# A change to a kernel

A Trainium2 kernel in Tile for eight cores. Each change is traced through the code before it is run; then its result is given, and at the end why.

## The inputs

From the reference program:

~~~python
kernel_name = 'mk_conv_preact_d1_conv_nchw128_13a5b9'
~~~

The reference program's inputs, by name, type and shape, before any split over the cores:

~~~text
x: bfloat16 [2, 128, 256, 256]
L0_conv_D: bfloat16 [1, 128]
L0_conv_A_re0: bfloat16 [128, 64]
L0_conv_A_im0: bfloat16 [128, 64]
L0_conv_C_re0: bfloat16 [2, 128, 64]
L0_conv_C_im0: bfloat16 [2, 128, 64]
L0_conv_log_dt0: bfloat16 [128]
L0_conv_A_re1: bfloat16 [128, 64]
L0_conv_A_im1: bfloat16 [128, 64]
L0_conv_C_re1: bfloat16 [2, 128, 64]
L0_conv_C_im1: bfloat16 [2, 128, 64]
L0_conv_log_dt1: bfloat16 [128]
~~~

## The kernel

This version passes the check below.

~~~python
import math
import concourse.bass as bass
from concourse import mybir
from concourse.kernels.custom_comms.operand import get_peer_info
from concourse.libnrt import PhysicalAddress, logical_to_physical_core_id
BF = mybir.dt.bfloat16
F32 = mybir.dt.float32
I32 = mybir.dt.int32
A = mybir.AluOpType
ACTF = mybir.ActivationFunctionType
MAGIC = float(1.5 * 2**23)
PI2 = 2.0 * math.pi
S = 3
NCH = 8
FIRST = (1, 1, 2)
def input_shard_spec():
    ch = ("core_a", "core_b", "hbm")
    spec = {"x": (None, ch, None, None), "L0_conv_D": (None, ch)}
    for k in "01":
        spec["L0_conv_A_re" + k] = (ch, None)
        spec["L0_conv_A_im" + k] = (ch, None)
        spec["L0_conv_C_re" + k] = (None, ch, None)
        spec["L0_conv_C_im" + k] = (None, ch, None)
        spec["L0_conv_log_dt" + k] = (ch,)
    return spec
def pieces(k):
    sizes = FIRST if k == 0 else (4,)
    lo = 0
    for n in sizes:
        yield lo, lo + n
        lo += n
def rev(ap, start, count):
    return bass.AP(ap.tensor, ap.offset + start * ap.ap[1][0], [list(ap.ap[0]), [-ap.ap[1][0], count]])
def bc(ap, dims):
    return bass.AP(ap.tensor, ap.offset, [list(ap.ap[0])] + [list(d) for d in dims])
def kernel(tc, ins, outs):
    nc = tc.nc
    out = outs[0]
    ins = {n: h[tuple(slice(None) for _ in h.shape)] for n, h in ins.items()}
    x = ins["x"]
    ov = out.rearrange("b c (p q) w -> p b c (q w)", p=128)
    xv = x.rearrange("b c (p q) w -> p b c (q w)", p=128)
    with (
        tc.sbuf_pool(name="const", bufs=1) as cp,
        tc.sbuf_pool(name="prep", bufs=1) as pp,
        tc.sbuf_pool(name="work", bufs=3) as wp,
        tc.tile_pool(name="scr", bufs=1, space=bass.MemoryType.DRAM) as dp,
        tc.psum_pool(name="psp", bufs=1) as psp,
        tc.psum_pool(name="pst", bufs=2) as pst,
        tc.psum_pool(name="psw", bufs=1) as psw,
        tc.psum_pool(name="psz", bufs=2) as psz,
        tc.psum_pool(name="psy", bufs=2) as psy,
    ):
        X = [cp.tile([128, 4, 512], BF, name=f"X{k}") for k in range(NCH)]
        O = [cp.tile([128, 4, 512], BF, name=f"O{k}") for k in range(NCH)]
        R = cp.tile([128, 7, S, 4, 512], BF, name="R")
        V_, S_, P_, G_ = nc.vector, nc.scalar, nc.tensor, nc.gpsimd
        nf = len(FIRST)
        TG = [None] + [cp.tile([128, 8, 257], BF, name=f"TG{g}") for g in range(1, 4)]
        away = cp.tile([8, 512], BF, name="away")
        shared = tc.collective(
            replica_groups=[list(range(8))],
            shared_outs=[R[:]] + [t[:] for t in TG[1:] + [away]],
            sems=7 * (S + nf - 1) + S + 6,
        )
        cc = shared.__enter__()
        order = tc.manual_schedule(
            engines={
                mybir.EngineType.PE,
                mybir.EngineType.DVE,
                mybir.EngineType.Activation,
                mybir.EngineType.SP,
                mybir.EngineType.Pool,
            }
        )
        order.__enter__()
        S_.preload_act_table(ACTF.Exp)
        idle = cp.tile([128, 256], BF, name="idle")
        V_.memset(idle[:], 0.0)
        ident = cp.tile([64, 64], BF, name="ident")
        V_.memset(ident[:], 0.0)
        li = cp.tile([128, 40], I32, name="li")
        spare = psw.tile([128, 256], F32, name="spare")
        def warm(n):
            for _ in range(n):
                P_.matmul(spare[:], idle[:, 0:128], idle[:], start=True, stop=True)
        pA = cp.tile([16, 2, 2, 64], BF, name="pA")
        pC = cp.tile([32, 2, 2, 64], BF, name="pC")
        ldt = cp.tile([128, 2, 16], BF, name="ldt")
        Db = cp.tile([128, 16], BF, name="Db")
        def load_x(k, lo=0, hi=4, queue=nc.sync):
            g, b = k // 2, k % 2
            queue.dma_start(out=X[k][:, lo:hi], in_=xv[:, b, 4 * g + lo : 4 * g + hi])
        for k in range(2):
            nc.sync.dma_start(out=pA[:, 1, k], in_=ins[f"L0_conv_A_im{k}"])
            S_.dma_start(out=pA[:, 0, k], in_=ins[f"L0_conv_A_re{k}"])
        for k, queue in enumerate((nc.sync, G_)):
            queue.dma_start(out=ldt[:, k], in_=ins[f"L0_conv_log_dt{k}"].partition_broadcast(128))
        for j, k, queue in ((0, 0, S_), (1, 0, nc.sync), (0, 1, S_), (1, 1, G_)):
            queue.dma_start(
                out=pC[:, j, k], in_=ins[f"L0_conv_C_{'im' if j else 're'}{k}"].rearrange("d h n -> (d h) n")
            )
        G_.affine_select(
            out=ident[:], in_=ident[:], compare_op=A.not_equal, fill=1.0, base=0, pattern=[[-1, 64]], channel_multiplier=1
        )
        G_.iota(li[:, 0:8], pattern=[[32, 8]], base=0, channel_multiplier=0)
        G_.iota(li[:, 8:40], pattern=[[1, 32]], base=0, channel_multiplier=0)
        G_.dma_start(out=Db[:], in_=ins["L0_conv_D"].rearrange("o h -> (o h)").partition_broadcast(128))
        for k in range(5):
            load_x(k)
        power = cp.tile([128, 1], F32, name="power")
        V_.memset(power[:], -0.5)
        L = cp.tile([128, 40], F32, name="L")
        phi = cp.tile([128, 5], F32, name="phi")
        for half, vals in enumerate(((0.25, 0.5, 0.25, 0.25, 0.0), (0.5, -0.25, 0.0, 0.25, 0.0))):
            for j, v in enumerate(vals):
                V_.memset(phi[64 * half : 64 * half + 64, j : j + 1], v)
        ones = cp.tile([128, 128], F32, name="ones")
        V_.memset(ones[:], 1.0 / (128.0 * 2048.0))
        column = cp.tile([128, 1], BF, name="column")
        V_.memset(column[:], 1.0)
        V_.tensor_copy(L[:], li[:])
        PTA = pst.tile([128, 2, 4, 2, 4], F32, name="PTA", tag="tb")
        PTC = pst.tile([128, 4, 4, 2, 4], F32, name="PTC", tag="tb")
        halves = [slice(0, 64), slice(64, 128)]
        for rows in halves:
            for j in range(2):
                for k in range(2):
                    P_.matmul(PTA[rows, j, :, k, :], pA[:, j, k], ident[0:16, 0:16], start=True, stop=True)
        for rows in halves:
            for j in range(2):
                for k in range(2):
                    P_.matmul(PTC[rows, 2 * j : 2 * j + 2, :, k, :], pC[:, j, k], ident[0:32, 0:32], start=True, stop=True)
        warm(7)
        dt = cp.tile([128, 32], F32, name="dt")
        S_.activation(
            dt[:].rearrange("p (g k h) -> p k g h", g=4, k=2), ldt[:].rearrange("p k (g h) -> p k g h", g=4), ACTF.Exp
        )
        PA = cp.tile([128, 2, 32], F32, name="PA")
        PC = cp.tile([128, 4, 32], F32, name="PC")
        ar = cp.tile([128, 32], F32, name="ar")
        at = cp.tile([128, 32], F32, name="at")
        V_.tensor_copy(PA[:], PTA[:].rearrange("p j g k h -> p j (g k h)"))
        V_.tensor_tensor(ar[:], PA[:, 0], dt[:], A.mult)
        XE = [pp.tile([128, 8, 40], F32, name=f"xe{g}") for g in range(4)]
        SB = [pp.tile([128, 144 if g == 0 else 128], F32, name=f"sb{g}") for g in range(4)]
        SV = [pp.tile([128, 8, 32], F32, name=f"sv{g}") for g in range(4)]
        E1 = cp.tile([128, 32], F32, name="E1")
        S_.activation(E1[:], ar[:], ACTF.Exp)
        def amplitudes(g, engine):
            xl = XE[g]
            engine.tensor_tensor(xl[:], bc(ar[:, 8 * g :], [[1, 8], [0, 40]]), bc(L[:], [[0, 8], [1, 40]]), A.mult)
            S_.activation(xl[:], xl[:], ACTF.Exp)
        def phases(g):
            e8 = at[:, 8 * g :]
            n = 144 if g == 0 else 128
            ya = pp.tile([128, 8, 8], F32, name=f"ya{g}", tag="ya", bufs=2)
            ta = pp.tile([128, 144], F32, name=f"ta{g}", tag="ta", bufs=2)
            yb = pp.tile([128, 8, 32], F32, name=f"yb{g}", tag="yb", bufs=2)
            tv = yb[:].rearrange("p e b -> p (e b)")
            ra = pp.tile([128, 144], F32, name=f"ra{g}", tag="ra")
            rv = pp.tile([128, 256], F32, name=f"rv{g}", tag="rv")
            V_.tensor_tensor(ya[:], bc(e8, [[1, 8], [0, 8]]), bc(L[:], [[0, 8], [1, 8]]), A.mult)
            V_.tensor_tensor(yb[:], bc(e8, [[1, 8], [0, 32]]), bc(L[:, 8:40], [[0, 8], [1, 32]]), A.mult)
            V_.tensor_tensor(
                ta[:, 0:128].rearrange("p (v e a) -> p v e a", v=2, e=8),
                bc(ya[:], [[0, 2], [8, 8], [1, 8]]),
                bc(phi[:], [[1, 2], [0, 8], [0, 8]]),
                A.add,
            )
            if g == 0:
                one_step(ta[:, 128:144], 0, 8)
                V_.tensor_scalar(PC[:], PTC[:].rearrange("p j g k h -> p j (g k h)"), 2.0, None, A.mult)
            V_.tensor_scalar(tv, tv, phi[:, 2:3], None, A.add)
            V_.tensor_scalar(ra[:, 0:n], ta[:, 0:n], MAGIC, MAGIC, A.add, A.subtract)
            V_.tensor_scalar(rv[:], tv, MAGIC, MAGIC, A.add, A.subtract)
            V_.tensor_tensor(ra[:, 0:n], ta[:, 0:n], ra[:, 0:n], A.subtract)
            if g == 0:
                V_.reciprocal(inv[:, :, 0:8], inv[:, :, 0:8])
            V_.tensor_tensor(rv[:], tv, rv[:], A.subtract)
            S_.activation(SB[g][:], ra[:, 0:n], ACTF.Sin, scale=PI2)
            S_.activation(SV[g][:].rearrange("p e b -> p (e b)"), rv[:], ACTF.Sin, scale=PI2)
        def one_step(dst, lo, n):
            V_.tensor_tensor(
                dst.rearrange("p (v e) -> p v e", v=2),
                bc(at[:, lo:], [[0, 2], [1, n]]),
                bc(phi[:, 3:5], [[1, 2], [0, n]]),
                A.add,
            )
        V_.scalar_tensor_tensor(at[:], PA[:, 1], 1.0 / PI2, dt[:], A.mult, A.mult)
        amplitudes(0, G_)
        S_.preload_act_table(ACTF.Sin)
        def small(name, n=1):
            return cp.tile([128, n, 32], F32, name=name)
        sq, inv, wv, q1, q2, Gv = small("sq", 2), small("inv"), small("wv", 2), small("q1", 4), small("q2", 4), small("Gv", 4)
        ec, h1, h2 = sq, q1, q2
        K = small("K", 4)
        G_.tensor_tensor(sq[:], PA[:], PA[:], A.mult)
        G_.tensor_tensor(inv[:, 0], sq[:, 0], sq[:, 1], A.add)
        def ratios(lo, n):
            e = slice(lo, lo + n)
            G_.tensor_tensor(wv[:, :, e], PA[:, :, e], bc(inv[:, 0, lo:], [[0, 2], [1, n]]), A.mult)
            G_.tensor_tensor(q1[:, :, e], PC[:, :, e], bc(wv[:, 0, lo:], [[0, 4], [1, n]]), A.mult)
            G_.tensor_tensor(q2[:, :, e], PC[:, :, e], bc(wv[:, 1, lo:], [[0, 4], [1, n]]), A.mult)
            G_.tensor_tensor(Gv[:, 0:2, e], q1[:, 0:2, e], q2[:, 2:4, e], A.add)
            G_.tensor_tensor(Gv[:, 2:4, e], q1[:, 2:4, e], q2[:, 0:2, e], A.subtract)
        def step_factor(engine, lo, n, turn):
            e = slice(lo, lo + n)
            engine.tensor_tensor(
                ec[:, :, e], turn.rearrange("p (v e) -> p v e", v=2), bc(E1[:, lo:], [[0, 2], [1, n]]), A.mult
            )
            yield
            engine.tensor_scalar(ec[:, 0, e], ec[:, 0, e], 1.0, None, A.subtract)
            engine.tensor_tensor(h2[:, :, e], Gv[:, :, e], bc(ec[:, 1, lo:], [[0, 4], [1, n]]), A.mult)
            engine.tensor_tensor(h1[:, :, e], Gv[:, :, e], bc(ec[:, 0, lo:], [[0, 4], [1, n]]), A.mult)
            yield
            engine.tensor_tensor(K[:, 0:2, e], h1[:, 0:2, e], h2[:, 2:4, e], A.subtract)
            engine.tensor_tensor(K[:, 2:4, e], h1[:, 2:4, e], h2[:, 0:2, e], A.add)
            yield
        phases(0)
        ratios(0, 8)
        XN, ends = {}, {}
        def stats(k):
            g = k // 2
            mv = wp.tile([128, 2], F32, name=f"mv{k}", tag="mv")
            st = wp.tile([128, 4], F32, name=f"st{k}", tag="st")
            sc = wp.tile([128, 2, 4], F32, name=f"sc{k}", tag="sc")
            sp = psp.tile([128, 4], F32, name=f"sp{k}", tag="sp")
            XN[k] = wp.tile([128, 4, 512], BF, name=f"xn{k}", tag="xn", bufs=2)
            def squares():
                S_.activation(O[k][:], X[k][:], ACTF.Square, accum_out=mv[:, 1:2])
            def sums():
                for i in range(16):
                    c, w = divmod(i, 4)
                    P_.matmul(sp[:, 0:1], X[k][:, c, 128 * w : 128 * w + 128], column[:], start=i == 0, stop=i == 15)
                V_.tensor_copy(mv[:, 0:1], sp[:, 0:1])
            def total():
                P_.matmul(sp[:, 2:4], ones[:], mv[:], start=True, stop=True)
                V_.tensor_copy(st[:, 0:2], sp[:, 2:4])
                V_.tensor_tensor(st[:, 2:3], st[:, 0:1], st[:, 0:1], A.mult)
                V_.tensor_tensor(st[:, 3:4], st[:, 1:2], st[:, 2:3], A.subtract)
                V_.tensor_scalar(st[:, 3:4], st[:, 3:4], 0.0, 1e-5, A.max, A.add)
            def root():
                v, y, w = st[:, 3:4], st[:, 1:2], st[:, 2:3]
                if k < 2:
                    G_.tensor_tensor(y, v, power[:], A.pow)
                    return
                yi = y.bitcast(I32)
                V_.tensor_scalar(yi, v.bitcast(I32), 1, None, A.logical_shift_right)
                V_.tensor_scalar(yi, yi, -1, 0x5F3759DF, A.mult, A.add)
                for _ in range(3):
                    V_.scalar_tensor_tensor(w, y, v, y, A.mult, A.mult)
                    V_.tensor_scalar(w, w, -0.5, 1.5, A.mult, A.add)
                    V_.tensor_tensor(y, y, w, A.mult)
            def scales():
                V_.scalar_tensor_tensor(st[:, 2:3], st[:, 0:1], -1.0, st[:, 1:2], A.mult, A.mult)
                d4 = Db[:, 4 * g : 4 * g + 4]
                V_.tensor_scalar(sc[:, 0], d4, st[:, 1:2], 1.0, A.mult, A.add)
                V_.tensor_scalar(sc[:, 1], d4, st[:, 2:3], None, A.mult)
            def normal(c):
                cs = slice(c, c + 1) if k == 0 else slice(0, 4)
                V_.tensor_scalar(XN[k][:, cs], X[k][:, cs], st[:, 1:2], st[:, 2:3], A.mult, A.add)
            def skip(c):
                lo, hi = sc[:, 0, c : c + 1], sc[:, 1, c : c + 1]
                if k == 0:
                    V_.tensor_scalar(O[k][:, c], X[k][:, c], lo, hi, A.mult, A.add)
                    return
                S_.activation(O[k][:, c], X[k][:, c], ACTF.Identity, bias=hi, scale=lo)
            return dict(squares=squares, sums=sums, total=total, root=root, scales=scales, normal=normal, skip=skip)
        first = stats(0)
        first["squares"]()
        first["sums"]()
        def backwards(ap, n):
            return bass.AP(ap.tensor, ap.offset + n - 1, [list(ap.ap[0]), [-1, n]])
        KS = {}
        def taps(g):
            xe, sb, sv = XE[g], SB[g], SV[g]
            own = step_factor(V_, 0, 8, sb[:, 128:144]) if g == 0 else iter(())
            next(own, None)
            V_.tensor_tensor(
                sb[:, 0:128].rearrange("p (v e a) -> p v e a", v=2, e=8),
                sb[:, 0:128].rearrange("p (v e a) -> p v e a", v=2, e=8),
                bc(xe[:], [[0, 2], [40, 8], [1, 8]]),
                A.mult,
            )
            next(own, None)
            V_.tensor_tensor(sv[:], sv[:], xe[:, :, 8:40], A.mult)
            next(own, None)
            M = pp.tile([128, 2, 8, 8], F32, name=f"M{g}", tag="M", bufs=2)
            t = pp.tile([128, 2, 8, 8], F32, name=f"t{g}", tag="t", bufs=2)
            for c in range(2):
                for dst, part in ((M, 0), (t, 1)):
                    first, way = (7, -1) if c == 0 else (0, 1)
                    V_.tensor_tensor(
                        dst[:, c],
                        bc(K[:, 2 * part + c, 8 * g :], [[1, 8], [0, 8]]),
                        bc(sb[:, 64 * part + first :], [[8, 8], [way, 8]]),
                        A.mult,
                    )
            V_.tensor_tensor(M[:], M[:], t[:], A.add)
            yield
            KS[g] = pp.tile([8, 8, 2, 32], BF, name=f"ks{g}", tag="ks", bufs=2)
            kp = [pst.tile([8, 4, 2, 32], F32, name=f"kp{g}{v}", tag="tb") for v in range(2)]
            for e in range(8):
                P_.matmul(kp[e // 4][:, e % 4, 0], M[:, 0, e], backwards(sv[:, e], 32), start=True, stop=True)
                P_.matmul(kp[e // 4][:, e % 4, 1], M[:, 1, e], sv[:, e], start=True, stop=True)
            yield
            for v in range(2):
                S_.activation(KS[g][:].rearrange("a (h v) c b -> a v h c b", v=2)[:, v], kp[v][:], ACTF.Copy)
            yield
        T = {}
        def rows(scr, lo=0, n=4):
            return bass.AP(scr.tensor, scr.offset + 1024 * lo, [[2, 128], [512, 2 * n], [1, 257]])
        def flat(scr):
            return scr.rearrange("e (c a b) -> a e c b", c=2, a=8)
        def toeplitz(g):
            if g == 0:
                scr = dp.tile([8, 512], BF, name=f"scr{g}")
                nc.sync.dma_start(out=flat(scr[:]), in_=KS[g][:])
                yield
                for lo, n in ((0, 1), (1, 3)):
                    t = cp.tile([128, n, 2, 258], BF, name=f"T{g}{lo}")
                    for c in range(n):
                        T[4 * g + lo + c] = t[:, c, 0], t[:, c, 1]
                    nc.sync.dma_start(out=t[:].rearrange("p h v f -> p (h v) f")[:, :, 0:257], in_=rows(scr[:], lo, n))
                return
            scr = dp.tile([8, 512], BF, name=f"scr{g}")
            t = TG[g]
            for c in range(4):
                T[4 * g + c] = t[:, 2 * c], t[:, 2 * c + 1]
            spread = cp.tile([128, 8, 257], BF, name=f"spread{g}", tag="spread")
            there, back = cc.sems[7 * (S + nf - 1) + S + 2 * (g - 1) :][:2]
            for arm in tc.SwitchCoreId([mybir.EngineType.Pool, mybir.EngineType.SP], n=128):
                rank = arm.logical % 8
                base = arm.logical - rank
                def pa(r):
                    phys = logical_to_physical_core_id(base + r, arm.node_id_4, trn_type="TRN2")
                    return PhysicalAddress.from_phys(phys, node_id=arm.pa.node_id)
                def send(r, out, in_, sem):
                    to = get_peer_info(arm.pa, pa(r))
                    cc.remote_dma(
                        out,
                        in_,
                        remote_sem=sem,
                        pid=to.peer_pid,
                        routing_id=to.peer_routing_id,
                        dma_engine_mask=to.peer_dma_mask,
                    )
                def arrivals(r):
                    return get_peer_info(pa(r), arm.pa).peer_dma_mask.bit_count()
                if rank == 0:
                    send(g, away[:], KS[g][:].rearrange("a e c b -> a (e c b)"), there)
                    cc.wait_inc(back, arrivals(g), acquire=[t[:]])
                    continue
                G_.dma_start(out=flat(scr[:]), in_=KS[g][:])
                G_.dma_start(out=t[:], in_=rows(scr[:]))
                if rank == g:
                    cc.wait_inc(there, arrivals(0), acquire=[away[:]])
                    lent = dp.tile([8, 512], BF, name="lent")
                    G_.dma_start(out=flat(lent[:]), in_=away[:].rearrange("a (e c b) -> a e c b", e=8, c=2))
                    G_.dma_start(out=spread[:], in_=rows(lent[:]))
                    send(0, t[:].rearrange("p e f -> p (e f)"), spread[:].rearrange("p e f -> p (e f)"), back)
            yield
        def gather(k, which=range(nf)):
            def rsem(r, i):
                return cc.sems[(r - 1) * (S + nf - 1) + (k % S if i == 0 else S + i - 1)]
            credit = cc.sems[7 * (S + nf - 1) :][:S]
            b, g, s = k % 2, k // 2, k % S
            travel = [(i, lo, hi) for i, (lo, hi) in enumerate(pieces(k)) if i in which]
            def free(arm, pa, r, slot, **kw):
                to = get_peer_info(arm.pa, pa(r))
                cc.remote_sem_update(
                    credit[slot],
                    pid=to.peer_pid,
                    routing_id=to.peer_routing_id,
                    dma_engine_mask=to.peer_dma_mask & -to.peer_dma_mask,
                    **kw,
                )
            for arm in tc.SwitchCoreId([mybir.EngineType.Pool, mybir.EngineType.SP], n=128):
                rank = arm.logical % 8
                base = arm.logical - rank
                def pa(r):
                    phys = logical_to_physical_core_id(base + r, arm.node_id_4, trn_type="TRN2")
                    return PhysicalAddress.from_phys(phys, node_id=arm.pa.node_id)
                if rank == 0:
                    if k == 0 and 0 in which:
                        load_x(NCH - 1)
                        cc.wait_entry_barrier(synchronizes=[R[:]])
                    for i, lo, hi in travel:
                        nc.sync.dma_start(out=ov[:, b, 4 * g + lo : 4 * g + hi], in_=O[k][:, lo:hi])
                        for r in (1, 4, 5, 2, 6, 7, 3):
                            slot = R[:, r - 1, s, lo:hi]
                            n = get_peer_info(pa(r), arm.pa).peer_dma_mask.bit_count()
                            cc.wait_inc(rsem(r, i), n, acquire=[slot])
                            ch = 16 * r + 4 * g
                            nc.sync.dma_start(out=ov[:, b, ch + lo : ch + hi], in_=slot)
                    if 0 <= k - 1 < NCH - S:
                        free(arm, pa, 1, (k - 1) % S, release=[R[:, :, (k - 1) % S]])
                else:
                    to = get_peer_info(arm.pa, pa(0))
                    if k >= S:
                        cc.wait_inc(credit[s], 1, block_collective=True)
                        if rank == 1:
                            for r in range(2, 8):
                                free(arm, pa, r, s)
                    for i, lo, hi in travel:
                        cc.remote_dma(
                            R[:, rank - 1, s, lo:hi],
                            O[k][:, lo:hi],
                            remote_sem=rsem(rank, i),
                            pid=to.peer_pid,
                            routing_id=to.peer_routing_id,
                            dma_engine_mask=to.peer_dma_mask,
                        )
                    if k == 0 and 0 in which:
                        load_x(NCH - 1, queue=G_)
        def rows_pass(n):
            k, c = divmod(n, 4)
            t1, xi = T[4 * (k // 2) + c][0], XN[k][:, c]
            z = psz.tile([128, 2, 256], F32, name=f"z{n}", tag="z")
            for cq in range(2):
                for rq in range(2):
                    lhs = bass.AP(xi.tensor, xi.offset + 256 * rq + cq, [list(xi.ap[0]), [2, 128]])
                    P_.matmul(z[:, cq], lhs, rev(t1, 255 + rq, 256), start=rq == 0, stop=rq == 1)
            zs = wp.tile([128, 2, 256], BF, name=f"zs{n}", tag="zs")
            ends[2] = S_.activation(zs[:], z[:], ACTF.Copy)
            return zs
        def columns_pass(n, zs):
            k, c = divmod(n, 4)
            t2 = T[4 * (k // 2) + c][1]
            y = psy.tile([128, 2, 256], F32, name=f"y{n}", tag="y")
            for iq in range(2):
                for cq in range(2):
                    zi = zs[:, cq]
                    lhs = bass.AP(zi.tensor, zi.offset + iq, [list(zi.ap[0]), [2, 128]])
                    ends[1] = P_.matmul(y[:, iq], lhs, rev(t2, 255 + cq, 256), start=cq == 0, stop=cq == 1)
            ends[0] = V_.tensor_tensor(O[k][:, c], y[:].rearrange("p q w -> p (q w)"), O[k][:, c], A.add)
        def convs(k, between=None):
            held = None
            for c in range(4):
                n = 4 * k + c
                zs = rows_pass(n)
                if held:
                    columns_pass(*held)
                held = n, zs
                if n == 0:
                    columns_pass(*held)
                    held = None
                if between:
                    between(c)
            columns_pass(*held)
        warm(10)
        one = taps(0)
        next(one)
        rest = cp.tile([128, 2, 48], F32, name="rest")
        turn = cp.tile([128, 48], F32, name="turn")
        one_step(rest[:, 0], 8, 24)
        V_.tensor_scalar(rest[:, 1], rest[:, 0], MAGIC, MAGIC, A.add, A.subtract)
        V_.reciprocal(inv[:, :, 8:32], inv[:, :, 8:32])
        V_.tensor_tensor(rest[:, 1], rest[:, 0], rest[:, 1], A.subtract)
        next(one)
        next(one)
        S_.activation(turn[:], rest[:, 1], ACTF.Sin, scale=PI2)
        load = toeplitz(0)
        next(load)
        load_x(5)
        next(load, None)
        load_x(6)
        S_.preload_act_table(ACTF.Exp)
        for g in range(1, 4):
            amplitudes(g, G_)
        S_.preload_act_table(ACTF.Sin)
        ratios(8, 24)
        first["total"]()
        first["root"]()
        for _ in step_factor(G_, 8, 24, turn[:]):
            pass
        phases(1)
        warm(10)
        second = stats(1)
        second["sums"]()
        warm(16)
        first["scales"]()
        first["normal"](0)
        first["skip"](0)
        for c in range(1, 4):
            first["normal"](c)
        two = taps(1)
        next(two)
        def between(c):
            if c == 0:
                gather(0, (0,))
                second["squares"]()
                next(two)
                next(two)
                for i in range(1, 4):
                    first["skip"](i)
            if c == 1:
                second["total"]()
                second["root"]()
            if c == 2:
                gather(0, (1,))
                next(toeplitz(1))
                second["scales"]()
                second["normal"](0)
        convs(0, between)
        behind = [ends[j].ins for j in range(3)]
        gather(0, (2,))
        second["skip"](0)
        convs(1, lambda c: second["skip"](c + 1) if c < 3 else None)
        order.__exit__(None, None, None)
        with tc.issue_after(behind[0]), tc.issue_after(behind[1]), tc.issue_after(behind[2]):
            gather(1)
            for k in range(2, NCH):
                one = stats(k)
                for name in ("squares", "sums", "total", "root", "scales"):
                    one[name]()
                one["normal"](0)
                for c in range(4):
                    one["skip"](c)
                for g in (2,) if k == 2 else ():
                    phases(g)
                    for _ in taps(g):
                        pass
                    for _ in toeplitz(g):
                        pass
                convs(k)
                gather(k)
                for g in (3,) if k == 2 else ():
                    phases(g)
                    for _ in taps(g):
                        pass
                    for _ in toeplitz(g):
                        pass
        shared.__exit__(None, None, None)
~~~

## The check

Each version is built for the chip and then run in the instruction-level simulator with its race detector on. The run must end, and the outputs must be finite and agree with the reference within bounds. A version can fail by a data race, a semaphore race, a deadlock, NaN or inf, wrong values, a read of memory that it has not written, or a refusal by the build. The simulator fills memory that was never written with NaN and refuses most reads of bytes that still belong to an earlier tile. Tile gives a tile its slot at its first write; tiles of one tag take their slots in the order in which the code first writes them, while other ready work may be reordered; a deadlock over slots is found when the kernel is built.

## Change 1, to the kernel above

~~~diff
--- before.py
+++ after.py
@@ -308,27 +308,32 @@
             for v in range(2):
                 S_.activation(KS[g][:].rearrange("a (h v) c b -> a v h c b", v=2)[:, v], kp[v][:], ACTF.Copy)
             yield
-        T = {}
+        T, SCR = {}, {}
         def rows(scr, lo=0, n=4):
             return bass.AP(scr.tensor, scr.offset + 1024 * lo, [[2, 128], [512, 2 * n], [1, 257]])
         def flat(scr):
             return scr.rearrange("e (c a b) -> a e c b", c=2, a=8)
-        def toeplitz(g):
-            if g == 0:
-                scr = dp.tile([8, 512], BF, name=f"scr{g}")
-                nc.sync.dma_start(out=flat(scr[:]), in_=KS[g][:])
-                yield
-                for lo, n in ((0, 1), (1, 3)):
-                    t = cp.tile([128, n, 2, 258], BF, name=f"T{g}{lo}")
-                    for c in range(n):
-                        T[4 * g + lo + c] = t[:, c, 0], t[:, c, 1]
-                    nc.sync.dma_start(out=t[:].rearrange("p h v f -> p (h v) f")[:, :, 0:257], in_=rows(scr[:], lo, n))
-                return
+        def toeplitz0():
+            g = 0
             scr = dp.tile([8, 512], BF, name=f"scr{g}")
+            nc.sync.dma_start(out=flat(scr[:]), in_=KS[g][:])
+            yield
+            for lo, n in ((0, 1), (1, 3)):
+                t = cp.tile([128, n, 2, 258], BF, name=f"T{g}{lo}")
+                for c in range(n):
+                    T[4 * g + lo + c] = t[:, c, 0], t[:, c, 1]
+                nc.sync.dma_start(out=t[:].rearrange("p h v f -> p (h v) f")[:, :, 0:257], in_=rows(scr[:], lo, n))
+        def toeplitz(g, step=0):
             t = TG[g]
             for c in range(4):
                 T[4 * g + c] = t[:, 2 * c], t[:, 2 * c + 1]
-            spread = cp.tile([128, 8, 257], BF, name=f"spread{g}", tag="spread")
+            if step == 0:
+                SCR[g] = (
+                    dp.tile([8, 512], BF, name=f"scr{g}"),
+                    dp.tile([8, 512], BF, name=f"lent{g}"),
+                    cp.tile([128, 8, 257], BF, name=f"spread{g}", tag="spread"),
+                )
+            scr, lent, spread = SCR[g]
             there, back = cc.sems[7 * (S + nf - 1) + S + 2 * (g - 1) :][:2]
             for arm in tc.SwitchCoreId([mybir.EngineType.Pool, mybir.EngineType.SP], n=128):
                 rank = arm.logical % 8
@@ -349,18 +354,19 @@
                 def arrivals(r):
                     return get_peer_info(pa(r), arm.pa).peer_dma_mask.bit_count()
                 if rank == 0:
-                    send(g, away[:], KS[g][:].rearrange("a e c b -> a (e c b)"), there)
-                    cc.wait_inc(back, arrivals(g), acquire=[t[:]])
-                    continue
-                G_.dma_start(out=flat(scr[:]), in_=KS[g][:])
-                G_.dma_start(out=t[:], in_=rows(scr[:]))
-                if rank == g:
-                    cc.wait_inc(there, arrivals(0), acquire=[away[:]])
-                    lent = dp.tile([8, 512], BF, name="lent")
-                    G_.dma_start(out=flat(lent[:]), in_=away[:].rearrange("a (e c b) -> a e c b", e=8, c=2))
-                    G_.dma_start(out=spread[:], in_=rows(lent[:]))
+                    if step == 0:
+                        send(g, away[:], KS[g][:].rearrange("a e c b -> a (e c b)"), there)
+                    else:
+                        cc.wait_inc(back, arrivals(g), acquire=[t[:]])
+                elif step == 0:
+                    nc.sync.dma_start(out=flat(scr[:]), in_=KS[g][:])
+                    nc.sync.dma_start(out=t[:], in_=rows(scr[:]))
+                    if rank == g:
+                        cc.wait_inc(there, arrivals(0), acquire=[away[:]])
+                        nc.sync.dma_start(out=flat(lent[:]), in_=away[:].rearrange("a (e c b) -> a e c b", e=8, c=2))
+                        nc.sync.dma_start(out=spread[:], in_=rows(lent[:]))
+                elif rank == g:
                     send(0, t[:].rearrange("p e f -> p (e f)"), spread[:].rearrange("p e f -> p (e f)"), back)
-            yield
         def gather(k, which=range(nf)):
             def rsem(r, i):
                 return cc.sems[(r - 1) * (S + nf - 1) + (k % S if i == 0 else S + i - 1)]
@@ -461,7 +467,7 @@
         next(one)
         next(one)
         S_.activation(turn[:], rest[:, 1], ACTF.Sin, scale=PI2)
-        load = toeplitz(0)
+        load = toeplitz0()
         next(load)
         load_x(5)
         next(load, None)
@@ -493,6 +499,7 @@
                 second["squares"]()
                 next(two)
                 next(two)
+                toeplitz(1)
                 for i in range(1, 4):
                     first["skip"](i)
             if c == 1:
@@ -500,12 +507,12 @@
                 second["root"]()
             if c == 2:
                 gather(0, (1,))
-                next(toeplitz(1))
                 second["scales"]()
                 second["normal"](0)
         convs(0, between)
         behind = [ends[j].ins for j in range(3)]
         gather(0, (2,))
+        toeplitz(1, 1)
         second["skip"](0)
         convs(1, lambda c: second["skip"](c + 1) if c < 3 else None)
         order.__exit__(None, None, None)
@@ -522,14 +529,14 @@
                     phases(g)
                     for _ in taps(g):
                         pass
-                    for _ in toeplitz(g):
-                        pass
+                    toeplitz(g)
                 convs(k)
                 gather(k)
                 for g in (3,) if k == 2 else ():
                     phases(g)
                     for _ in taps(g):
                         pass
-                    for _ in toeplitz(g):
-                        pass
+                    toeplitz(g)
+                if k in (3, 4):
+                    toeplitz(k - 1, 1)
         shared.__exit__(None, None, None)
~~~

### Trace

1. The diff, hunk by hunk.
 - `T, SCR = {}, {}` adds a dictionary. `toeplitz0` takes over the `g == 0` branch, with the same two `T0*` tiles and `scr0`.
 - `toeplitz(g, step)` makes `scr{g}`, `lent{g}` and `spread{g}` at step 0 and keeps them in `SCR[g]`. `spread{g}` keeps `tag="spread"` in `cp`, which has `bufs=1`.
 - The arms are split. Step 0 holds rank 0's send to `away`, the local loads and rank g's fill of `spread`. Step 1 holds rank 0's `wait_inc(back, ...)` and rank g's send out of `spread`. The local DMAs move from `G_` to `nc.sync`.
 - `load = toeplitz0()`.
 - `toeplitz(1)` moves from `c == 2` to `c == 0`; `toeplitz(1, 1)` follows `gather(0, (2,))`.
 - In the late loop, step 0 of g=2 and g=3 stays at k=2. Step 1 runs at `k in (3, 4)` with `toeplitz(k - 1, 1)`.

2. `toeplitz0`: does the generator still stop in the same places? `next(load)` runs the scr write up to `yield`, and `next(load, None)` runs the two loads and ends. T[0] comes from tile (0,1), T[1..3] from (1,3). Both are set before `convs(0)`, so nothing changes.

3. New names. `SCR[1]` is set at c == 0 of `convs(0)` and read at `toeplitz(1, 1)`. `SCR[2]` and `SCR[3]` are set at k=2 and read at k=3 and k=4. Every step-1 call finds its entry. `lent{g}` is written and read in step 0 only; three 8 KiB DRAM scratches at most.

4. Moved DMAs. `flat(scr[:])` from KS has 32-element runs and `rows` reads 257-element runs with overlapping sources. The Trainium skill lets a DMA source repeat, and gives SP plain copies through hardware descriptors. No cast, transpose or accumulate appears. The write to `scr` followed by the read of `scr` on one queue needs a completion wait, since two DMAs on one engine are not ordered; both go through tracked tiles, so Tile emits that wait. `lent` and `spread` are tracked the same way.

5. Is KS[1] ready when `toeplitz(1)` is issued at c == 0? `next(two); next(two)` stand just before it: the first issues the `kp` matmuls, the second the copies into `KS[1]`. The code writes KS[1] first, so `toeplitz(1)` reads written data.

6. Cross-core waits for g=1 under the manual order. Rank 0: `gather(0,(0,))` waits for all seven pieces, then sends to rank 1's `away`. Ranks 1..7: remote send of piece 0, then the local loads; rank 1 then waits on `there`. Rank 0's send needs only piece 0, which rank 1 sent earlier. Next come pieces 1 and 2, then `toeplitz(1,1)`: rank 1 sends from `spread1`, rank 0 waits on `back`. Rank 1's send depends on `there`, already met. No cycle for g=1.

7. Semaphores. Indices for g=1,2,3 start at 7*(3+3-1)+3 = 38: (38,39), (40,41), (42,43). The count is 35+3+6 = 44, so 43 is the last. Each has one sender and one wait, which leaves no second increment to confuse.

8. `TG[g]` on rank 0 is acquired at step 1. g=1: before `convs(2)`. g=2: at the end of k=3, before `convs(4)`. g=3: at the end of k=4, before `convs(6)`. The consumers follow in code, so no unwritten read.

9. `away`: rank 0 writes it on rank 1, then rank 2, then rank 3, each a different core. One write per core closes the reuse question.

10. The `spread` slot. One slot of 8*257*2 = 4112 bytes per partition serves three tiles. First trip: `spread1` is filled at `toeplitz(1)` and last read at `toeplitz(1, 1)`, both before `order.__exit__`. Then `spread2` is first written at k=2 in `toeplitz(2)`. Its predecessor's last reader is earlier in the code, so that is fine.

11. Second handover. In code order: `toeplitz(2)` at k=2 writes `spread2`; `convs(2)`, `gather(2)`; `toeplitz(3)` at k=2 first writes `spread3`; then all of k=3 with `convs(3)` and `gather(3)`; then `toeplitz(2, 1)` with `send(0, ..., spread[:]...)` reading `spread2`. The slot is released only after all accessors of `spread2`, among them that send. So `spread3`'s first write must wait for an instruction that the code issues later. In the old code both were inside one call, so the order was fill, send, next fill.

12. Does separation by rank help? `spread2` is touched on rank 2 and `spread3` on rank 3, yet one program is scheduled with all arms in it, and the slot is shared by the tiles, not by cores. The arms therefore do not free it.

13. Can the scheduler bring `toeplitz(2, 1)` forward? This part is outside the manual order, so ready work may move. But the send sits in a `SwitchCoreId` over Pool and SP, as does the blocked `toeplitz(3)`, and `gather(3)` between them holds `cc.wait_inc(credit[s], 1, block_collective=True)` (k=3 ≥ S), which by its name holds back later collective operations such as this send. To escape, `gather(3)` and `toeplitz(2, 1)` would both have to overtake `toeplitz(3)`, which itself holds remote sends and waits. The ordering rules of these switch blocks are not printed. If they keep code order on Pool and SP, then `toeplitz(3)` waits for the slot, the slot waits for `toeplitz(2, 1)`, and that waits behind `toeplitz(3)`: a closed cycle.

14. Third handover: none follows `spread3`. The `yb`, `M`, `ks` tags are used as before, two buffers with all readers earlier in code; rank 0's KS send stays in step 0.

15. Weighing. Data paths, semaphore indices and written-before-read order hold. The fault met first is the single `spread` slot, whose handover from `spread2` to `spread3` now stands before the last read of `spread2`. The likely outcome is a slot deadlock at build; the remaining chance of a pass lies in the scheduler lifting the two later blocks past the blocked one.

Verdict before the run: it deadlocks (chance of passing: 30 in 100).

### Result

The version deadlocked.

~~~text
concourse.bass_interp.DeadlockException: Deadlock detected!
Tile spread3_3362 (needed by I-3363, BassTileSwitchBlock from kernel.py::338) is waiting for a slot of tag 'spread' of pool 'const' (bufs=1); all of that tag's slots are held by spread2_2604.
Tile xn6_5750 (needed by I-5788, InstTensorScalarPtr from kernel.py::262) is waiting for a slot of tag 'xn' of pool 'work' (bufs=2); all of that tag's slots are held by xn4_4365, xn5_5074.
If the tiles on a line above must be live at the same time, raise bufs= for their tag or give some of them another tag.
Core 0, ins I-3751, BassTileSwitchBlock from kernel.py::385 deadlocked waiting for instruction I-3389, InstRemoteDMAHostgenTriggerAnt from kernel.py::346 to start in instruction I-3751
Core 0, ins I-3751, BassTileSwitchBlock from kernel.py::385 deadlocked waiting for instruction I-3415, InstRemoteWaitInc from kernel.py::365 to start in instruction I-3751
Core 0, ins I-3751, BassTileSwitchBlock from kernel.py::385 deadlocked waiting for instruction I-3566, InstRemoteWaitInc from kernel.py::365 to start in instruction I-3751
Core 0, ins I-3751, BassTileSwitchBlock from kernel.py::385 deadlocked waiting for instruction I-3616, InstRemoteDMAHostgenTriggerAnt from kernel.py::346 to start in instruction I-3751
~~~

## Trying a fix

Step 11 found it: spread3_3362, first written by the toeplitz(3) block I-3363, needs the one 'spread' slot that spread2_2604 holds until toeplitz(2, 1). The gather block I-3751, likely gather(3), waits behind that block. The xn6_5750 line follows, since convs(4) needs TG[2].

~~~diff
--- before.py
+++ after.py
@@ -537,6 +537,7 @@
                     for _ in taps(g):
                         pass
-                    toeplitz(g)
                 if k in (3, 4):
                     toeplitz(k - 1, 1)
+                if k == 3:
+                    toeplitz(3)
         shared.__exit__(None, None, None)
~~~

The last read of spread2 now precedes the first write of spread3, so one slot serves. A second slot would add 4112 bytes to about 212,700 already counted against 208 KiB. KS[3] lives in one of two buffers with no later user, SCR[3] is set before k=4, and TG[3] still arrives before convs(6). The remaining risk is a race in the moved SP loads or the earlier g=1 block, hidden so far. Chance of passing: 80 in 100.

The patched version passed the check.

The run confirms that `spread3` gets the slot once `toeplitz(2, 1)` stands before `toeplitz(3)`, and neither feared race was reported; the patched version was not run on a chip. The patch cures the fault and keeps both steps apart. With one slot, `spread3` could not be filled while `spread2` awaited its send in any case; the patch moves the whole fill for g=3, with its local loads, from k=2 to k=3. Calling `toeplitz(2, 1)` just before `toeplitz(3)` at k=2 is another candidate place, untested. The space total of about 212,700 was not tested by a larger version.

## Why change 1 failed

The rule comes from the code and the message: tiles of one single-slot tag (`bufs=1`) are live one at a time, and a tile holds its slot until its last access. The last reader must therefore be able to run before the next tile's first write. Other ready work may be reordered, but here the last reader was held. The `block_collective=True` wait in `gather(3)` runs on Pool and holds the collective's later sends, among them the one in `toeplitz(2, 1)`, and the message shows a gather block, I-3751, itself waiting for remote operations numbered between I-3363 and it, which by that place are those of `toeplitz(3)`. Before the change, each call of `toeplitz` for g = 1, 2, 3 held both the fill of `spread` and its send, so every handover came after the last read.

On a chip. The build stops while the instructions are being ordered, so no program exists and nothing reaches a chip.

The trace in hindsight. The forecast was right, and by the real cause: step 11 decided it, with step 12 adding that the arms of different ranks do not free the slot.

Step 6 is false in "`gather(0,(0,))` waits for all seven pieces, then sends": that `wait_inc` has no `block_collective=True`, so it executes nothing and holds no engine; later accesses to its `acquire` buffers wait. The same holds for its waits on `there` and `back`: the read of `away` and the later uses of `TG[1]` wait, not the calls. Its "Rank 0's send needs only piece 0" is false too: that send reads `KS[1]`, not a piece in `R`. The step's finding of no cycle for g=1 stands, since the patched version keeps both g=1 calls where the change put them and passed.

Step 13 rested on ordering rules that are not printed, and said so. The result settles its doubt: the later blocks did not overtake `toeplitz(3)`. The semaphore count of 44 in step 7 and the 4112 bytes in step 10 recount correctly.

To carry over. When a change splits one call into an early fill and a late read, check each single-slot tag made there: the last reader of one tile must be able to run before the first write of the next tile of that tag, even when different cores use them. Placing it earlier in the code is the sure way; a reader placed later must not be held behind that write, as a send of the same collective was here.
